# Causal multi-head attention block with layer norm and quantised feed-forward

A Trainium2 kernel in raw Bass, and a series of changes to it. Each change is traced through the code, then its result is given.

`project` normalises the input and stores Q and K as three bf16 parts and V with columns of ones to DRAM. `attend` runs 16 iterations of four heads: the tensor engine computes 40 score steps and their `values` products for one iteration while it interleaves the `max_tile` items, 162 per iteration, for the next (the first `EARLY` for the one after it), and the vector engine reduces those items to row maxima that enter Q as extra rows. Scalar takes exponentials into a ring of `prob` buffers and copies each finished chunk to `ust`; gpsimd masks diagonal blocks; sync loads chunks, stores `u_d`, and brings the row sums back for inversion. `finish` multiplies by the inverses, projects, adds the residual and runs the feed-forward part. Counting semaphores order all of it, several with an initial credit equal to the number of free slots.

## The inputs

The reference program's inputs, by name, type and shape:

~~~text
L0_attn_x: float32 [4, 2048, 256]
L0_attn_Wq: float32 [256, 256]
L0_attn_Wk: float32 [256, 256]
L0_attn_Wv: float32 [256, 256]
L0_attn_Wo: float32 [256, 256]
L0_attn_bo: float32 [256]
L0_ffn_rhs: float32 [256, 256]
~~~

## The kernel

This version passes the check below. Parts that the changes do not touch are left out, as marked.

~~~python
import concourse.bass as bass
from concourse import mybir
from contextlib import ExitStack
F32 = mybir.dt.float32
BF16 = mybir.dt.bfloat16
ALU = mybir.AluOpType
ACT = mybir.ActivationFunctionType
AX = mybir.AxisListType
B, S, D = 4, 2048, 256
H, DH = 16, 16
P = 128
TOK = B * S
CH = 512
NCH = S // CH
TPC = CH // P
KC = D // P
G = 4
NG = H // G
ITS = B * NG
NT = S // P
PARTS = 3
TERMS = [(0, 0), (0, 1), (1, 0), (1, 1), (0, 2), (2, 0)]
ROWS = DH * len(TERMS)
STACK = ROWS + PARTS
NEG = -3.0e38
EPS = 1e-5
MAGIC = 12582912.0
SCALE = float(DH) ** -0.5
def chunk_pairs():
    return [(a, k) for k in reversed(range(NCH)) for a in reversed(range(k, NCH))]
MAX_ITEMS = [(h, a * TPC + t, k) for a, k in chunk_pairs() for t in range(TPC) for h in range(G)]
STEPS = [(c, kb) for c in reversed(range(NCH)) for kb in range(TPC * (c + 1))]
NMAX = len(MAX_ITEMS) + 2
NSTEP = len(STEPS)
LAG = 3
PRING = 5
SPREAD = 35
EARLY = 16
def step_cols(c, kb):
    return max(0, kb - TPC * c) * P
def over_batches(eng, body):
    with eng.Fori(0, B - 1) as b:
        body(b, False)
    body(B - 1, True)
def hold(eng, sem, value, passed):
    eng.wait_ge(sem, value)
    eng.sem_inc(passed, 1)
def build(nc, x, Wq, Wk, Wv, Wo, bo, Wf, out):
    x_t = x.rearrange("b s d -> (b s) d")
    out_t = out.rearrange("b s d -> (b s) d")
    def dram(name, shape, dt):
        return nc.dram_tensor(name, shape, dt, kind="Internal").ap()
    qk_d = [dram("q_parts", (PARTS, B * D, S), BF16), dram("k_parts", (PARTS, B * D, S), BF16)]
    v_d = dram("v_ones", (ITS, P, NT, G * 32), F32)
    u_d = dram("unnormalised", (ITS * G, 32, S), F32)
    r_d = dram("inverse_sums", (ITS * G, S), F32)
    with ExitStack() as ctx:
        passed = {e: ctx.enter_context(nc.semaphore(f"passed_{e}")) for e in ("sp", "pool", "dve")}
        PS = ctx.enter_context(nc.psum_tensor("psum", [P, 8, 512], F32))
        identf = ctx.enter_context(nc.sbuf_tensor("identf", [P, P], F32))
        identb = ctx.enter_context(nc.sbuf_tensor("identb", [P, P], BF16))
        mask = ctx.enter_context(nc.sbuf_tensor("mask", [P, CH], F32))
        eps = ctx.enter_context(nc.sbuf_tensor("eps", [P, 1], F32))
        constants(nc, passed, identf, identb, mask, eps)
        project(nc, passed, x_t, Wq, Wk, Wv, qk_d, v_d, PS, identf, eps)
        attend(nc, passed, qk_d, v_d, u_d, r_d, PS, identb, mask)
        finish(nc, passed, x_t, Wo, bo, Wf, u_d, r_d, out_t, PS, identf, identb, eps)
def constants(nc, passed, identf, identb, mask, eps):
    with ExitStack() as ctx:
        set_ = ctx.enter_context(nc.semaphore("c_set"))
        done = ctx.enter_context(nc.semaphore("c_done"))
        block = ctx.enter_context(nc.Block())
        @block.gpsimd
        def _(pool):
            nc.gpsimd.memset(identf[:], 0.0).then_inc(set_, 1)
            nc.gpsimd.memset(identb[:], 0.0).then_inc(set_, 1)
            nc.gpsimd.memset(mask[:], 0.0).then_inc(set_, 1)
            nc.gpsimd.memset(eps[:], EPS).then_inc(done, 1)
            hold(pool, set_, 3, passed["pool"])
            for m in (identf, identb):
                nc.gpsimd.affine_select(out=m[:], in_=m[:], compare_op=ALU.not_equal, fill=1.0, base=0,
                                        pattern=[[-1, P]], channel_multiplier=1).then_inc(done, 1)
            nc.gpsimd.affine_select(out=mask[:, CH - P:], in_=mask[:, CH - P:], compare_op=ALU.is_ge, fill=NEG,
                                    base=0, pattern=[[-1, P]], channel_multiplier=1).then_inc(done, 1)
            hold(pool, done, 4, passed["pool"])
def project(nc, passed, x_t, Wq, Wk, Wv, qk_d, v_d, PS, identf, eps):
    ctx = ExitStack()
    with ctx:
        def sb(name, shape, dt=F32):
            return ctx.enter_context(nc.sbuf_tensor(name, shape, dt))
        def sem(name):
            return ctx.enter_context(nc.semaphore(name))
# ... lines 93 to 121 left out
        STORES = 2 * PARTS + NG
        block = ctx.enter_context(nc.Block())
        def ahead(b, c, k):
            return b + (c + k) // NCH, (c + k) % NCH
        @block.sync
        def _(sp):
            def load(b, c):
                sp.dma_start(xs[c % 2][:], x_t[bass.ds((b * NCH + c) * CH, CH), :]
                             .rearrange("(t p) d -> p t d", p=P)).then_inc(x_in[c % 2], 16)
            for s in range(2):
                sp.sem_inc(stored[s], 16)
            hold(sp, ones_set, 2, passed["sp"])
            load(0, 0)
            for t, src in zip(w, (Wq, Wk, Wv)):
                sp.dma_start(t[:], src.rearrange("(k p) n -> p k n", p=P)).then_inc(w_in, 16)
            load(0, 1)
            def batch(b, last):
                for c in range(NCH):
                    n, s = b * NCH + c, c % 2
                    if not (last and c + 2 >= NCH):
                        hold(sp, xn_ready, n + 1, passed["sp"])
                        load(*ahead(b, c, 2))
                    hold(sp, lo_ready, n * 2 + 2, passed["sp"])
                    for i in range(2):
                        for p in range(PARTS):
                            sp.dma_start(qk_d[i][p, bass.ds(b * D, D), c * CH:(c + 1) * CH]
                                         .rearrange("(o r) t -> r o t", r=P),
                                         part[s][p][:, i]).then_inc(stored[s], 16)
                    hold(sp, v_staged, n + 2, passed["sp"])
                    for g in range(NG):
                        sp.dma_start(v_d[bass.ds(b * NG + g, 1), :, c * TPC:(c + 1) * TPC, :]
                                     .rearrange("o p k d -> (o p) k d"),
                                     vst[s][:, :, g * G:(g + 1) * G, :].rearrange("p t h d -> p t (h d)")
                                     ).then_inc(stored[s], 16)
            over_batches(sp, batch)
            for s in range(2):
                hold(sp, stored[s], 16 + B * NCH // 2 * 16 * STORES, passed["sp"])
        @block.vector
        def _(dve):
            def layernorm(b, c):
                n, s = b * NCH + c, c % 2
                dve.wait_ge(tposed, n + 1)
                dve.wait_ge(x_in[s], (b * 2 + c // 2 + 1) * 16)
                for t in range(TPC):
                    i = nc.vector.bn_stats(stats[s][:, t, :], xs[s][:, t, :])
                i.then_inc(stats_done, 1)
                hold(dve, stats_done, n + 1, passed["dve"])
                for t in range(TPC):
                    i = nc.vector.bn_aggr(mv[s][:, t, :], stats[s][:, t, :])
                i.then_inc(var_ready, 1)
                dve.wait_ge(std_ready, n + 1)
                nc.vector.reciprocal(rstd[s][:], std[s][:]).then_inc(rstd_ready, 1)
                dve.wait_ge(rstd_ready, n + 1)
                for t in range(TPC):
                    i = nc.vector.tensor_scalar(xn[s][:, t, :], xs[s][:, t, :], mv[s][:, t, 0:1],
                                                rstd[s][:, t:t + 1], ALU.subtract, ALU.mult)
                i.then_inc(xn_ready, 1)
            def split(b, c):
                n, s = b * NCH + c, c % 2
                dve.wait_ge(stored[s], (b * 2 + c // 2) * (16 * STORES) + 16)
                for i in range(2):
                    dve.wait_ge(hi_ready, n * 2 + i + 1)
                    nc.vector.tensor_tensor(rest[s][:, i], PS[:, 2 + 2 * i:4 + 2 * i, :], part[s][0][:, i],
                                            ALU.subtract).then_inc(rest_ready, 1)
                for i in range(2):
                    dve.wait_ge(mid_ready, n * 2 + i + 1)
                    nc.vector.tensor_tensor(part[s][2][:, i], rest[s][:, i], part[s][1][:, i],
                                            ALU.subtract).then_inc(lo_ready, 1)
            for s in range(2):
                nc.vector.memset(vst[s][:, :, :, DH:32], 1.0).then_inc(ones_set, 1)
            dve.sem_inc(rest_ready, 2)
            layernorm(0, 0)
            def batch(b, last):
                for c in range(NCH):
                    if not (last and c + 1 >= NCH):
                        layernorm(*ahead(b, c, 1))
                    split(b, c)
            over_batches(dve, batch)
        @block.scalar
        def _(act):
            def root(b, c):
                n, s = b * NCH + c, c % 2
                act.wait_ge(var_ready, n + 1)
                nc.scalar.activation(std[s][:], mv[s][:, :, 1], ACT.Sqrt, bias=eps[:, 0:1]).then_inc(std_ready, 1)
            def take_xT(b, c):
                n, s = b * NCH + c, c % 2
                act.wait_ge(v_ready, n)
                act.wait_ge(tposed, n + 3)
                nc.scalar.copy(xnT[s][:], PS[:, 0:2, :]).then_inc(xT_ready, 1)
            act.sem_inc(v_staged, 1)
            root(0, 0)
            act.wait_ge(tposed, 3)
            nc.scalar.copy(xnT[0][:], PS[:, 0:2, :]).then_inc(xT_ready, 1)
            def batch(b, last):
                for c in range(NCH):
                    n, s = b * NCH + c, c % 2
                    more = not (last and c + 1 >= NCH)
                    if more:
                        root(*ahead(b, c, 1))
                    act.wait_ge(stored[s], (b * 2 + c // 2) * (16 * STORES) + 16)
                    for i in range(2):
                        act.wait_ge(qk_ready, n * 2 + i + 1)
                        nc.scalar.copy(part[s][0][:, i], PS[:, 2 + 2 * i:4 + 2 * i, :]).then_inc(hi_ready, 1)
                    if more:
                        take_xT(*ahead(b, c, 1))
                    for i in range(2):
                        act.wait_ge(rest_ready, n * 2 + i + 3)
                        nc.scalar.copy(part[s][1][:, i], rest[s][:, i]).then_inc(mid_ready, 1)
                    act.wait_ge(v_ready, n + 2)
                    nc.scalar.copy(vst[s][:, :, :, 0:DH],
                                   PS[:, 6:8, :].rearrange("p b (t h d) -> p (b t) h d", h=H, d=DH)
                                   ).then_inc(v_staged, 1)
            over_batches(act, batch)
        @block.tensor
        def _(pe):
            def transpose(b, c):
                n, s = b * NCH + c, c % 2
                pe.wait_ge(xn_ready, n + 1)
                for f in range(KC):
                    for t in range(TPC):
                        i = nc.tensor.transpose(PS[:, f, t * P:(t + 1) * P], xn[s][:, t, f * P:(f + 1) * P],
                                                identf[:])
                i.then_inc(tposed, 1)
            pe.sem_inc(tposed, 2)
            pe.sem_inc(v_ready, 1)
            transpose(0, 0)
            pe.wait_ge(w_in, 48)
            def batch(b, last):
                for c in range(NCH):
                    n, s = b * NCH + c, c % 2
                    pe.wait_ge(xT_ready, n + 1)
                    for i in range(2):
                        pe.wait_ge(rest_ready, n * 2 + i + 1)
                        for o in range(KC):
                            for k in range(KC):
                                m = nc.tensor.matmul(PS[:, 2 + 2 * i + o, :], w[i][:, k, o * P:(o + 1) * P],
                                                     xnT[s][:, k, :], start=k == 0, stop=k == KC - 1)
                        m.then_inc(qk_ready, 1)
                    if not (last and c + 1 >= NCH):
                        transpose(*ahead(b, c, 1))
                    pe.wait_ge(v_staged, n + 1)
                    for t in range(TPC):
                        for k in range(KC):
                            m = nc.tensor.matmul(PS[:, 6 + t // 2, (t % 2) * D:(t % 2 + 1) * D],
                                                 xnT[s][:, k, t * P:(t + 1) * P], w[2][:, k, :],
                                                 start=k == 0, stop=k == KC - 1)
                    m.then_inc(v_ready, 1)
            over_batches(pe, batch)
def attend(nc, passed, qk_d, v_d, u_d, r_d, PS, identb, mask):
    ctx = ExitStack()
    SN = G * S // P
    with ctx:
        def sb(name, shape, dt=F32):
            return ctx.enter_context(nc.sbuf_tensor(name, shape, dt))
        def sem(name):
            return ctx.enter_context(nc.semaphore(name))
        Q = [sb(f"Q{p}", [STACK, G, S], BF16) for p in range(2)]
        K = [sb(f"K{p}", [STACK, G, S], BF16) for p in range(2)]
        V = [sb(f"V{p}", [P, NT, G * 32]) for p in range(2)]
        prob = [sb(f"prob{s}", [P, G, CH]) for s in range(PRING)]
        ust = [sb(f"ust{s}", [P, CH]) for s in range(2)]
        junk = [sb(f"junk{s}", [P, CH], BF16) for s in range(NCH)]
        pmax = sb("pmax", [P, G, NT, NCH])
        negm = sb("negm", [P, 2, 2 * NT])
        negr = sb("negr", [P, 2, 2 * NT])
        mparts = sb("mparts", [P, 2, PARTS, 2 * NT], BF16)
        sums = sb("sums", [P, SN])
        inv = sb("inv", [P, SN])
        mT = sb("mT", [PARTS * 2 * NT, 2, P], BF16)
        chunk_in = [[sem(f"chunk_in{p}{c}") for c in range(NCH)] for p in range(2)]
        init = sem("init")
        mrows_in = sem("mrows_in")
        sums_in = sem("sums_in")
        inv_ready = sem("inv_ready")
        r_stored = sem("r_stored")
        s_ready = sem("s_ready")
        exp_done = sem("exp_done")
        masked = sem("masked")
        p_free = sem("p_free")
        u_ready = sem("u_ready")
        u_staged = sem("u_staged")
        u_stored = [sem(f"u_stored{s}") for s in range(2)]
        mx_ready = sem("mx_ready")
        mx_free = sem("mx_free")
        comb = sem("comb")
        mp_ready = sem("mp_ready")
        mT_ready = sem("mT_ready")
        LOADS = 2 * len(TERMS) + 1
        COMB = 4
        MROWS = 16 * 2 * PARTS
        block = ctx.enter_context(nc.Block())
        RING, UBANKS = 3, 1
        MRING = 8 - RING - UBANKS
        SB, UB, MB = 0, RING, RING + UBANKS
        NS = NSTEP * G
        def score_slot(p, i):
            return ((1 - p) * NS + i) % RING
        def last_user(p, i):
            n = (1 - p) * NS + i
            back = next(b for b in range(1, 2 * RING) if (n - b) % (2 * NS) % RING == score_slot(p, i))
            return i - back
        def max_slot(p, k):
            assert 2 * NMAX % MRING == 0
            return MB + (p * NMAX + k) % MRING
        def iterations(eng, body, pairs=ITS // 2 - 1):
            body(0, 0)
            with eng.Fori(0, pairs) as j:
                body(j, 1)
                body(j + 1, 0)
            for it in range(2 * pairs + 1, ITS):
                body(it // 2, it % 2)
        def exists(j, p, k):
            return not isinstance(j, int) or 0 <= 2 * j + p + k < ITS
        def before(j, p):
            return (j, 0) if p == 1 else (j - 1, 1)
        def after(j, p):
            return (j, 1) if p == 0 else (j + 1, 0)
        @block.sync
        def _(sp):
            def load(j, p, c):
                it = j * 2 + p
                cols = slice(c * CH, (c + 1) * CH)
                for st, i in ((Q[p], 0), (K[p], 1)):
                    for t, term in enumerate(TERMS):
                        sp.dma_start(st[t * DH:(t + 1) * DH, :, cols],
                                     qk_d[i][term[i], bass.ds(it * (G * DH), G * DH), cols]
                                     .rearrange("(h d) t -> d h t", d=DH)).then_inc(chunk_in[p][c], 16)
                sp.dma_start(V[p][:, c * TPC:(c + 1) * TPC, :],
                             v_d[bass.ds(it, 1), :, c * TPC:(c + 1) * TPC, :]
                             .rearrange("o p k d -> (o p) k d")).then_inc(chunk_in[p][c], 16)
            def max_rows(j, p):
                it = j * 2 + p
                hold(sp, mT_ready, it + 1, passed["sp"])
                for a in range(2):
                    for i in range(PARTS):
                        sp.dma_start(Q[p][ROWS + i:ROWS + i + 1, 2 * a:2 * a + 2, :]
                                     .rearrange("p h (q n) -> p (h q) n", n=P),
                                     mT[i * 2 * NT:(i + 1) * 2 * NT, a, :]).then_inc(mrows_in, 16)
            def sums_to(it):
                for s in range(2):
                    hold(sp, u_stored[s], it * 32 + 48, passed["sp"])
                sp.dma_start(sums[:], u_d[bass.ds(it * G, G), DH, :].rearrange("h (a n) -> h a n", n=SN)
                             ).then_inc(sums_in, 16)
            def inverses_from(it):
                hold(sp, inv_ready, it + 1, passed["sp"])
                sp.dma_start(r_d[bass.ds(it * G, G), :].rearrange("h (a n) -> (h a) n", n=SN),
                             inv[:]).then_inc(r_stored, 16)
            sp.sem_inc(r_stored, 16)
            for s in range(2):
                sp.sem_inc(u_stored[s], 16)
            for p in range(2):
                for c in reversed(range(NCH)):
                    load(0, p, c)
            max_rows(0, 0)
            def body(j, p):
                it = j * 2 + p
                for ci, c in enumerate(reversed(range(NCH))):
                    hold(sp, u_staged, it * NCH + ci + 3, passed["sp"])
                    sp.dma_start(u_d[bass.ds(it * G, G), :, c * CH:(c + 1) * CH].rearrange("h r t -> (h r) t"),
                                 ust[ci % 2][:]).then_inc(u_stored[ci % 2], 16)
                    if exists(j, p, 2):
                        load(j + 1, p, c)
                    if ci == 0 and exists(j, p, -1):
                        inverses_from(it - 1)
                    if ci == 1 and exists(j, p, 1):
                        max_rows(*after(j, p))
                sums_to(it)
            iterations(sp, body, ITS // 2 - 2)
            inverses_from(ITS - 1)
            hold(sp, r_stored, ITS * 16 + 16, passed["sp"])
        @block.tensor
        def _(pe):
            def max_tile(j, p, k):
                it = j * 2 + p
                pe.wait_ge(mx_free, it * NMAX + k + 1)
                bank = PS[:, max_slot(p, k), :]
                if k >= len(MAX_ITEMS):
                    a = k - len(MAX_ITEMS)
                    if a == 0:
                        pe.wait_ge(mp_ready, it + 1)
                    nc.tensor.transpose(bank.bitcast(BF16)[0:PARTS * 2 * NT, 0:P],
                                        mparts[:, a].rearrange("p x q -> p (x q)"), identb[:]
                                        ).then_inc(mx_ready, 1)
                    return
                h, qt, kc = MAX_ITEMS[k]
                if k % (G * TPC) == 0:
                    for c in {qt // TPC, kc}:
                        pe.wait_ge(chunk_in[p][c], (j + 1) * (16 * LOADS))
                n = CH if kc < qt // TPC else (qt % TPC + 1) * P
                nc.tensor.matmul(bank[:, 0:n], Q[p][0:ROWS, h, qt * P:(qt + 1) * P],
                                 K[p][0:ROWS, h, kc * CH:kc * CH + n], start=True, stop=True
                                 ).then_inc(mx_ready, 1)
            def values(j, p, k):
                it = j * 2 + p
                c, kb = STEPS[k]
                lo = step_cols(c, kb)
                ci = NCH - 1 - c
                if kb == 0:
                    pe.wait_ge(u_staged, it * NCH + ci + 3 - UBANKS)
                pe.wait_ge(exp_done, it * NS + (k + 1) * G + RING)
                if kb >= TPC * c:
                    pe.wait_ge(masked, it * NT + ci * TPC + kb - TPC * c + 1)
                last = kb == TPC * (c + 1) - 1
                for h in range(G):
                    m = nc.tensor.matmul(PS[32 * h:32 * h + 32, UB + ci % UBANKS, lo:CH], V[p][:, kb, 32 * h:32 * h + 32],
                                         prob[k % PRING][:, h, 0:CH - lo], start=kb == 0, stop=last,
                                         skip_group_check=True)
                m.then_inc(p_free, 1)
            cols = [CH - step_cols(*s) for s in STEPS]
            cost = [70 + (CH if k < q // TPC else (q % TPC + 1) * P) for h, q, k in MAX_ITEMS]
            upto = [EARLY + sum(sum(cost[EARLY:n + 1]) * sum(cols[:SPREAD]) <= sum(cost[EARLY:]) * sum(cols[:k + 1])
                                for n in range(EARLY, len(cost))) for k in range(NSTEP)]
            def body(j, p):
                it = j * 2 + p
                nj, np_ = after(j, p)
                more = exists(j, p, 1)
                early = list(range(EARLY)) if exists(j, p, 2) else []
                pe.wait_ge(mrows_in, it * MROWS + MROWS)
                if not more:
                    for c in range(NCH):
                        pe.wait_ge(chunk_in[p][c], (j + 1) * (16 * LOADS))
                done = EARLY
                for k, (c, kb) in enumerate(STEPS):
                    todo = list(range(done, upto[k])) if more else []
                    done = upto[k]
                    if more and k == SPREAD + 1:
                        todo += range(len(MAX_ITEMS), NMAX)
                    todo = [(nj, np_, i) for i in todo]
                    if k > SPREAD + 1:
                        n = -(-len(early) // (NSTEP - k))
                        todo += [(j + 1, p, i) for i in early[:n]]
                        early = early[n:]
                    lo = step_cols(c, kb)
                    for h in range(G):
                        i = k * G + h
                        pe.wait_ge(exp_done, it * NS + last_user(p, i) + 1 + RING)
                        nc.tensor.matmul(PS[:, SB + score_slot(p, i), 0:CH - lo], K[p][:, h, kb * P:(kb + 1) * P],
                                         Q[p][:, h, c * CH + lo:(c + 1) * CH], start=True, stop=True
                                         ).then_inc(s_ready, 1)
                        if todo:
                            max_tile(*todo.pop(0))
                        if h == 1:
                            if k >= LAG:
                                values(j, p, k - LAG)
                            elif exists(j, p, -1):
                                values(*before(j, p), NSTEP + k - LAG)
                    for i in todo:
                        max_tile(*i)
                if not more:
                    for k in range(NSTEP - LAG, NSTEP):
                        values(j, p, k)
            pe.sem_inc(p_free, PRING)
            pe.wait_ge(init, 3)
            for k in range(NMAX):
                max_tile(0, 0, k)
            for k in range(EARLY):
                max_tile(0, 1, k)
            iterations(pe, body, ITS // 2 - 2)
        @block.scalar
        def _(act):
            act.sem_inc(exp_done, RING)
            act.sem_inc(u_staged, 2)
            ends = [k for k, (c, kb) in enumerate(STEPS) if kb == TPC * (c + 1) - 1]
            def take(j, p, ci):
                it = j * 2 + p
                act.wait_ge(p_free, it * NSTEP + PRING + ends[ci] + 1)
                act.wait_ge(u_stored[ci % 2], it * 32 + ci // 2 * 16 + 16)
                nc.scalar.copy(ust[ci % 2][:], PS[:, UB + ci % UBANKS, :]).then_inc(u_staged, 1)
            def body(j, p):
                it = j * 2 + p
                for k, (c, kb) in enumerate(STEPS):
                    n = CH - step_cols(c, kb)
                    act.wait_ge(p_free, it * NSTEP + k + 1)
                    for h in range(G):
                        i = k * G + h
                        act.wait_ge(s_ready, it * NS + i + 1)
                        nc.scalar.activation(prob[k % PRING][:, h, 0:n], PS[:, SB + score_slot(p, i), 0:n],
                                             ACT.Exp, scale=SCALE).then_inc(exp_done, 1)
                    if k - LAG in ends:
                        take(j, p, ends.index(k - LAG))
                    if k == LAG - 1 and exists(j, p, -1):
                        take(*before(j, p), NCH - 1)
                if not exists(j, p, 1):
                    take(j, p, NCH - 1)
            iterations(act, body)
        @block.gpsimd
        def _(pool):
            for p in range(2):
                nc.gpsimd.memset(K[p][ROWS:STACK, :, :], 1.0).then_inc(init, 1)
            def body(j, p):
                it = j * 2 + p
                for k, (c, kb) in enumerate(STEPS):
                    if kb < TPC * c:
                        continue
                    hold(pool, exp_done, it * NS + (k + 1) * G + RING, passed["pool"])
                    d = prob[k % PRING][:, :, 0:P]
                    nc.gpsimd.affine_select(out=d, in_=d, compare_op=ALU.is_ge, fill=0.0, base=0,
                                            pattern=[[0, G], [1, P]], channel_multiplier=-1).then_inc(masked, 1)
            iterations(pool, body)
        @block.vector
        def _(dve):
            def invert(it):
                dve.wait_ge(sums_in, it * 16 + 16)
                dve.wait_ge(r_stored, it * 16 + 16)
                nc.vector.reciprocal(inv[:], sums[:]).then_inc(inv_ready, 1)
            def maxima(j, p, sums_of=None):
                it = j * 2 + p
                n_diag = 0
                for k, (h, qt, kc) in enumerate(MAX_ITEMS):
                    if sums_of is not None and k == len(MAX_ITEMS) // 2:
                        invert(sums_of)
                    if kc < qt // TPC:
                        dve.wait_ge(mx_ready, it * NMAX + k + 1)
                    else:
                        hold(dve, mx_ready, it * NMAX + k + 1, passed["dve"])
                    bank = PS[:, max_slot(p, k), :]
                    o = pmax[:, h, qt, kc:kc + 1]
                    if kc < qt // TPC:
                        nc.vector.tensor_reduce(o, bank, axis=AX.X, op=ALU.max).then_inc(mx_free, 1)
                    else:
                        n = (qt % TPC + 1) * P
                        nc.vector.tensor_tensor_reduce(out=junk[n_diag % len(junk)][:, 0:n], in0=bank[:, 0:n],
                                                       in1=mask[:, CH - n:CH], scale=1.0, scalar=NEG, op0=ALU.add,
                                                       op1=ALU.max, accum_out=o).then_inc(mx_free, 1)
                        n_diag += 1
                dve.wait_ge(mx_free, it * NMAX + len(MAX_ITEMS) + MRING)
                neg = negm[:].rearrange("p a q -> p (a q)")
                nc.vector.tensor_reduce(neg, pmax[:].rearrange("p h q c -> p (h q) c"), axis=AX.X, op=ALU.max,
                                        negate=True).then_inc(comb, 1)
                dve.wait_ge(comb, it * COMB + 1)
                nc.vector.tensor_copy(mparts[:, :, 0, :], negm[:]).then_inc(comb, 1)
                dve.wait_ge(comb, it * COMB + 2)
                nc.vector.tensor_tensor(negr[:], negm[:], mparts[:, :, 0, :], ALU.subtract).then_inc(comb, 1)
                dve.wait_ge(comb, it * COMB + 3)
                nc.vector.tensor_copy(mparts[:, :, 1, :], negr[:]).then_inc(comb, 1)
                dve.wait_ge(comb, it * COMB + 4)
                nc.vector.tensor_tensor(mparts[:, :, 2, :], negr[:], mparts[:, :, 1, :],
                                        ALU.subtract).then_inc(mp_ready, 1)
                if exists(j, p, -1):
                    dve.wait_ge(mrows_in, it * MROWS)
                for a in range(2):
                    k = len(MAX_ITEMS) + a
                    dve.wait_ge(mx_ready, it * NMAX + k + 1)
                    i = nc.vector.tensor_copy(mT[:, a, :],
                                              PS[:, max_slot(p, k), :].bitcast(BF16)[0:PARTS * 2 * NT, 0:P])
                    i.then_inc(mx_free, 1)
                dve.wait_ge(mx_free, it * NMAX + NMAX + MRING)
                dve.sem_inc(mT_ready, 1)
            dve.sem_inc(mx_free, MRING)
            nc.vector.memset(pmax[:], NEG).then_inc(init, 1)
            dve.wait_ge(init, 3)
            maxima(0, 0)
            def body(j, p):
                prev = j * 2 + p - 1 if exists(j, p, -1) else None
                if exists(j, p, 1):
                    maxima(*after(j, p), sums_of=prev)
                else:
                    invert(prev)
            iterations(dve, body)
            invert(ITS - 1)
def finish(nc, passed, x_t, Wo, bo, Wf, u_d, r_d, out_t, PS, identf, identb, eps):
    ctx = ExitStack()
    with ctx:
        def sb(name, shape, dt=F32):
            return ctx.enter_context(nc.sbuf_tensor("f_" + name, shape, dt))
        def sem(name):
            return ctx.enter_context(nc.semaphore("f_" + name))
# ... lines 589 to 646 left out
        LOADS = 1 + 2 * KC
        YB, TB, ZB = 0, 4, 6
        block = ctx.enter_context(nc.Block())
        def steps(eng, step, peeled=1):
            for c in range(NCH):
                step(-1, c)
            with eng.Fori(0, B - peeled) as b:
                for c in range(NCH):
                    step(b, c)
            for b in range(B - peeled, B):
                for c in range(NCH):
                    step(b, c)
        def ahead(b, c, k, do):
            b2, c2 = b + (c + k) // NCH, (c + k) % NCH
            if not isinstance(b2, int) or 0 <= b2 < B:
                do(b2, c2)
        @block.sync
        def _(sp):
            def load(b, c):
                n, s = b * NCH + c, c % 4
                hold(sp, x1_ready, n + 1, passed["sp"])
                hold(sp, y_ready, n + 1, passed["sp"])
                for o in range(KC):
                    heads = bass.ds(b * H + o * (P // DH), P // DH)
                    sp.dma_start(us[s][:, o, :], u_d[heads, 0:DH, c * CH:(c + 1) * CH]).then_inc(x_in[s], 16)
                    src = r_d[heads, c * CH:(c + 1) * CH].unsqueeze(1).to_broadcast([P // DH, DH, CH])
                    sp.dma_start(rs[s][:, o, :], src).then_inc(x_in[s], 16)
                sp.dma_start(xs[s][:], x_t[bass.ds(n * CH, CH), :]
                             .rearrange("(t p) d -> p t d", p=P)).then_inc(x_in[s], 16)
            def store(b, c):
                n, s = b * NCH + c, c % 2
                hold(sp, yo_ready, n + 5, passed["sp"])
                sp.dma_start(out_t[bass.ds(n * CH, CH), :].rearrange("(t p) d -> p t d", p=P),
                             yo[s][:]).then_inc(out_done[s], 16)
            sp.dma_start(wf[:], Wf.rearrange("(k p) n -> p k n", p=P)).then_inc(w_in, 16)
            sp.dma_start(bo_in[:], bo.rearrange("(o n) -> o n", o=1)).then_inc(w_in, 16)
            for s in range(2):
                sp.sem_inc(out_done[s], 16)
            load(0, 0)
            sp.dma_start(wo[:], Wo.rearrange("(k p) n -> p k n", p=P)).then_inc(w_in, 16)
            load(0, 1)
            hold(sp, bo_parts, 8, passed["sp"])
            sp.dma_start(bo3[:], bo_row[:].rearrange("o p h n -> o p (h n)")).then_inc(bo3_in, 16)
            def step(b, c):
                ahead(b, c, 0, store)
                ahead(b, c, 6, load)
            steps(sp, step, peeled=2)
            for s in range(2):
                hold(sp, out_done[s], 16 + B * NCH // 2 * 16, passed["sp"])
        @block.gpsimd
        def _(pool):
            def divide(b, c):
                n = b * NCH + c
                hold(pool, x_in[c % 4], (b + 1) * (16 * LOADS), passed["pool"])
                hold(pool, y_ready, n + 1, passed["pool"])
                nc.gpsimd.tensor_tensor(oT[c % 2][:], us[c % 4][:], rs[c % 4][:], ALU.mult).then_inc(oT_ready, 1)
            def residual(b, c):
                n, s = b * NCH + c, c % 2
                hold(pool, tmp_ready, n + 2, passed["pool"])
                hold(pool, out_done[s], (b * 2 + c // 2) * 16 + 16, passed["pool"])
                nc.gpsimd.tensor_tensor(yo[s][:], tmp[s][:], x1[c % 4][:], ALU.add).then_inc(yo_ready, 1)
            pool.sem_inc(oT_ready, 2)
            pool.sem_inc(yo_ready, 4)
            def step(b, c):
                ahead(b, c, 4, divide)
                ahead(b, c, 0, residual)
            steps(pool, step)
        @block.tensor
        def _(pe):
            def out_proj_half(b, c, second=False):
                n, s = b * NCH + c, c % 2
                if not second:
                    pe.wait_ge(x1_ready, n + 3)
                bank = PS[:, YB + 2 * s + second, :]
                nc.tensor.matmul(bank, ones3[:], bo3[:], start=True, stop=False,
                                 skip_group_check=True)
                if not second:
                    pe.wait_ge(oT_ready, n + 3)
                for t in range(2):
                    for k in range(KC):
                        m = nc.tensor.matmul(bank[:, t * D:(t + 1) * D],
                                             oT[s][:, k, (2 * second + t) * P:(2 * second + t + 1) * P], wo[:, k, :],
                                             start=False, stop=k == KC - 1, skip_group_check=True)
# ... lines 730 to 770 left out
            def step(b, c):
                ahead(b, c, 0, transpose)
                ahead(b, c, 3, out_proj_half)
                ahead(b, c, 0, ffn)
                ahead(b, c, 3, lambda b, c: out_proj_half(b, c, True))
            steps(pe, step)
        @block.scalar
        def _(act):
            def root(b, c):
                n, s = b * NCH + c, c % 4
                act.wait_ge(var_ready, n + 1)
                nc.scalar.activation(std[s][:], mv[s][:, :, 1], ACT.Sqrt, bias=eps[:, 0:1]).then_inc(std_ready, 1)
            def normalise(b, c):
                n, s = b * NCH + c, c % 4
                act.wait_ge(shift_ready, n + 1)
                for t in range(TPC):
                    i = nc.scalar.activation(hn[c % 2][:, t, :], x1[s][:, t, :], ACT.Identity,
                                             scale=rstd[s][:, t:t + 1], bias=shift[s][:, t:t + 1])
                i.then_inc(hn_ready, 1)
            def over_scale(b, c):
                n, s = b * NCH + c, c % 4
                act.wait_ge(inv_ready, n + 1)
                for t in range(TPC):
                    i = nc.scalar.activation(hq[c % 2][:, t, :], hn[c % 2][:, t, :], ACT.Copy,
                                             scale=inv[s][:, t:t + 1])
                i.then_inc(hq_ready, 1)
            def take_hT(b, c):
                n, s = b * NCH + c, c % 2
                act.wait_ge(hT_ps, n + 1)
                nc.scalar.copy(hT[s][:].rearrange("p k t -> p (k t)"),
                               PS[:, TB, :].bitcast(BF16)).then_inc(hT_ready, 1)
            act.sem_inc(hT_ready, 1)
            def step(b, c):
                ahead(b, c, 0, take_hT)
                ahead(b, c, 2, root)
                ahead(b, c, 1, over_scale)
                ahead(b, c, 2, normalise)
            steps(act, step)
        @block.vector
        def _(dve):
# ... lines 811 to 841 left out
            dve.wait_ge(wt, 6)
            nc.vector.tensor_scalar(wqT[:], wfT[:], MAGIC, None, ALU.subtract).then_inc(wt, 1)
            dve.wait_ge(wpe, 3)
            nc.vector.tensor_copy(wq[:].rearrange("p k n -> p (k n)"), PS[:, ZB, :].bitcast(BF16)[:, 0:KC * D]
# ... lines 846 to 848 left out
            def add_x(b, c):
# ... lines 850 to 859 left out
                i.then_inc(stats_done, 1)
                hold(dve, stats_done, n + 1, passed["dve"])
                for t in range(TPC):
                    i = nc.vector.bn_aggr(mv[s][:, t, :], stats[c % 2][:, t, :])
                i.then_inc(var_ready, 1)
            def one_over_std(b, c):
                n, s = b * NCH + c, c % 4
                dve.wait_ge(std_ready, n + 1)
                nc.vector.reciprocal(rstd[s][:], std[s][:]).then_inc(rstd_ready, 1)
                dve.wait_ge(rstd_ready, n + 1)
                nc.vector.scalar_tensor_tensor(out=shift[s][:], in0=mv[s][:, :, 0], scalar=-1.0, in1=rstd[s][:],
                                               op0=ALU.mult, op1=ALU.mult).then_inc(shift_ready, 1)
# ... lines 872 to 881 left out
            def integers(b, c):
                n, s = b * NCH + c, c % 2
                dve.wait_ge(hq_ready, n + 1)
                nc.vector.tensor_scalar(hr[s][:], hq[s][:], MAGIC, MAGIC - 127.0, ALU.add, ALU.max
                                        ).then_inc(rounded, 1)
                dve.wait_ge(rounded, n + 1)
                nc.vector.tensor_scalar(hi[s][:], hr[s][:], MAGIC + 127.0, MAGIC, ALU.min, ALU.subtract
                                        ).then_inc(hi_ready, 1)
# ... lines 890 to 898 left out
            def step(b, c):
                ahead(b, c, 2, add_x)
                ahead(b, c, 1, row_scales)
                ahead(b, c, 2, one_over_std)
                ahead(b, c, 0, scaled)
                ahead(b, c, 1, integers)
            steps(dve, step)
_INS = ['L0_attn_x', 'L0_attn_Wq', 'L0_attn_Wk', 'L0_attn_Wv', 'L0_attn_Wo', 'L0_attn_bo', 'L0_ffn_rhs']
def kernel(**inputs):
# ... lines 908 to 913 left out
    for name in _INS:
        a = _np.ascontiguousarray(inputs[name])
        arrays[f"in_{name}"] = a
        args.append(nc.dram_tensor(f"in_{name}", a.shape, _mybir.dt.from_np(a.dtype), kind="ExternalInput").ap())
    out = nc.dram_tensor("out_0", (B, S, D), F32, kind="ExternalOutput").ap()
# ... lines 919 to 922 left out
~~~

## The check

Each version is built for the chip and then run in the instruction-level simulator with its race detector on. The run must end, and the outputs must be finite and agree with the reference within bounds. A version can fail by a data race (a PSUM bank conflict among them), a semaphore race, a deadlock, NaN or inf, wrong values, a read of memory that it has not written, or a refusal by the build. The simulator fills memory that was never written with NaN and refuses most reads of bytes that still belong to an earlier tile.

## Change 1, to the kernel above

~~~diff
--- before.py
+++ after.py
@@ -528,7 +528,7 @@
                 it = j * 2 + p
                 n_diag = 0
                 for k, (h, qt, kc) in enumerate(MAX_ITEMS):
-                    if sums_of is not None and k == len(MAX_ITEMS) // 2:
+                    if sums_of is not None and k == len(MAX_ITEMS) * 5 // 8:
                         invert(sums_of)
                     if kc < qt // TPC:
                         dve.wait_ge(mx_ready, it * NMAX + k + 1)
~~~

The change moves the vector engine's `invert(sums_of)` inside `maxima` from half of `MAX_ITEMS` to five eighths. Two things are to be checked: whether `max_tile` can supply every item ahead of the new point without depending on work that sync issues only after `inverses_from`, and whether `sums` and `inv` are each overwritten only after their previous contents have been read.

`len(MAX_ITEMS) * 5 // 8` is 160 * 5 // 8 = 100, so `invert(it - 1)` now stands between items 99 and 100 of iteration `it + 1`. `upto[18]` is 98 and `upto[19]` is 102, so the tensor engine issues item 99 in step 19 of iteration `it`. The `chunk_in` loads for `it + 1` and `max_rows` for `it` were issued in body `it - 1`. Step 19 also runs `values` of step 16, which needs `u_staged` at `it * 4 + 3`, the first take; that take needs `u_stored[0]` at `it * 32 + 16`, a count `sums_to(it - 1)` had already held for. `sums_in` comes from that same `sums_to`. The new point is reached without anything behind `inverses_from(it - 1)`.

`sums_to(it)` closes body `it`, after `inverses_from(it - 1)` held `inv_ready` at `it`, which the reciprocal reading `sums` increments. `invert(it)` waits for `r_stored` at `it * 16 + 16`: the initial 16 plus `it` completed stores of `inv`. Both buffers are read before they are rewritten.

Verdict: it passes the check.

Result: the version passed the check.

## Change 2, on top of change 1

~~~diff
--- before.py
+++ after.py
@@ -32,10 +32,10 @@
 STEPS = [(c, kb) for c in reversed(range(NCH)) for kb in range(TPC * (c + 1))]
 NMAX = len(MAX_ITEMS) + 2
 NSTEP = len(STEPS)
-LAG = 3
-PRING = 5
+LAG = 2
+PRING = 4
 SPREAD = 35
-EARLY = 16
+EARLY = 24
 def step_cols(c, kb):
     return max(0, kb - TPC * c) * P
 def over_batches(eng, body):
@@ -358,8 +358,7 @@
                                      .rearrange("p h (q n) -> p (h q) n", n=P),
                                      mT[i * 2 * NT:(i + 1) * 2 * NT, a, :]).then_inc(mrows_in, 16)
             def sums_to(it):
-                for s in range(2):
-                    hold(sp, u_stored[s], it * 32 + 48, passed["sp"])
+                hold(sp, r_stored, it * 16 + 16, passed["sp"])
                 sp.dma_start(sums[:], u_d[bass.ds(it * G, G), DH, :].rearrange("h (a n) -> h a n", n=SN)
                              ).then_inc(sums_in, 16)
             def inverses_from(it):
@@ -382,11 +381,18 @@
                     if exists(j, p, 2):
                         load(j + 1, p, c)
                     if ci == 0 and exists(j, p, -1):
-                        inverses_from(it - 1)
-                    if ci == 1 and exists(j, p, 1):
-                        max_rows(*after(j, p))
-                sums_to(it)
+                        for s in range(2):
+                            hold(sp, u_stored[s], it * 32 + 16, passed["sp"])
+                        sums_to(it - 1)
+                    if ci == 1:
+                        if exists(j, p, -1):
+                            inverses_from(it - 1)
+                        if exists(j, p, 1):
+                            max_rows(*after(j, p))
             iterations(sp, body, ITS // 2 - 2)
+            for s in range(2):
+                hold(sp, u_stored[s], 16 + ITS * NCH // 2 * 16, passed["sp"])
+            sums_to(ITS - 1)
             inverses_from(ITS - 1)
             hold(sp, r_stored, ITS * 16 + 16, passed["sp"])
         @block.tensor
@@ -476,7 +482,7 @@
                 max_tile(0, 0, k)
             for k in range(EARLY):
                 max_tile(0, 1, k)
-            iterations(pe, body, ITS // 2 - 2)
+            iterations(pe, body)
         @block.scalar
         def _(act):
             act.sem_inc(exp_done, RING)
~~~

The change resets `LAG`, `PRING` and `EARLY`, issues `sums_to` and `inverses_from` later on sync, makes `sums_to` wait on `r_stored`, and gives the tensor engine the default `iterations` count. Two things are to be checked: whether every early `max_tile` that the tensor loop issues has a matching load counted in `chunk_in`, and whether every `sums_to` follows completion of the `u_d` stores it reads.

`iterations(pe, body)` takes `pairs` = 7, so the `Fori` covers iterations 1 to 14. Inside it `j` is no int and `exists(j, p, 2)` is true, so iteration 14 also gets `early` items, for `(j + 1, p)` = (8, 0). Sync keeps `ITS // 2 - 2` = 6 and peels iteration 14, where `exists(7, 0, 2)` tests 16 < 16 and issues no load. `chunk_in[0][3]` therefore ends at 8 loads * 13 * 16 = 1664. Early items start at step 37: after head 0's score, `max_tile(8, 0, 0)` waits for 9 * 208 = 1872.

The tensor engine stays there. Scalar lacks head 1's score of step 37; the third take (`ends[2]` = 35, plus `LAG` 2) follows that step, so `u_staged` stays at 60 while sync needs 14 * 4 + 2 + 3 = 61. No queue can add a ninth load: deadlock.

Each `sums_to(it - 1)` does follow holds on both `u_stored` at `it * 32 + 16`, the initial 16 plus two stores per iteration, so that place is sound.

Verdict: it deadlocks.

Result: the version deadlocked.

~~~text
DeadlockException: Deadlock detected!
simulate(): machine quiescent with 8 timeline(s) still parked — deadlock:
  The program has branches, so an instruction said to be still to come may never run.
  Core 0: PE is stuck at I-6260 (Matmult, kernel.py:417): chunk_in03 (Sem128) is 1664 and must be >= 1872. Everything found on this core that adds to it has run; SP I-1666 (DMACopy, kernel.py:349) is the last in program order.
  Core 0: PL is stuck at I-9539 (EventSemaphore, just before kernel.py:524): exp_done (Sem139) is 2392 and must be >= 2395. ACT I-7377 (Activation, kernel.py:504) adds 1 on each pass of its loop, and ACT is stuck in that loop at I-8893; 479 more instructions would add to it.
[cut]
~~~

## Change 3, to the kernel above

~~~diff
--- before.py
+++ after.py
@@ -32,10 +32,10 @@
 STEPS = [(c, kb) for c in reversed(range(NCH)) for kb in range(TPC * (c + 1))]
 NMAX = len(MAX_ITEMS) + 2
 NSTEP = len(STEPS)
-LAG = 3
-PRING = 5
+LAG = 2
+PRING = 4
 SPREAD = 35
-EARLY = 16
+EARLY = 24
 def step_cols(c, kb):
     return max(0, kb - TPC * c) * P
 def over_batches(eng, body):
~~~

The change lowers `LAG` to 2 and `PRING` to 4, and raises `EARLY` to 24. Two things are to be checked: whether `p_free` lets `exp` rewrite a `prob` buffer only after the `values` call that reads it, without a circular wait, and whether the early `max_tile` items, now reaching a second chunk pair, find their `chunk_in` loads issued in time.

`p_free` starts at `PRING` = 4 and gains 1 on the last head's matmul of each `values`; the Trainium skill, "TensorE: Matmul & The Clock Gate", has matmuls complete in program order. Exponentials of step k wait for `it * NSTEP + k + 1`, hence for `values` through step k - 4, the last reader of `prob[k % 4]`; 40 % 4 = 0 keeps the slots aligned across iterations. `values` of k - 4 is issued in step k - 2 after two scores, which need exponentials of step k - 3 or older. Every wait points backwards, so no circle forms.

`EARLY` = 24 covers the 16 items of pair (3, 3) and eight of (3, 2), eight each in steps 37, 38 and 39. Item 16, in step 39, needs chunks 3 and 2. Sync issues chunk 2 after the second take, which scalar makes after step 27 + 2 = 29, and ahead of `max_rows`. The `inverses_from` before it needs item 79, issued by step 15 (`upto[15]` = 89). Both loads are issued without needing step 39.

Verdict: it passes the check.

Result: the version passed the check.

## Change 4, to the kernel above

~~~diff
--- before.py
+++ after.py
@@ -382,11 +382,18 @@
                     if exists(j, p, 2):
                         load(j + 1, p, c)
                     if ci == 0 and exists(j, p, -1):
-                        inverses_from(it - 1)
-                    if ci == 1 and exists(j, p, 1):
-                        max_rows(*after(j, p))
-                sums_to(it)
+                        for s in range(2):
+                            hold(sp, u_stored[s], it * 32 + 16, passed["sp"])
+                        sums_to(it - 1)
+                    if ci == 1:
+                        if exists(j, p, -1):
+                            inverses_from(it - 1)
+                        if exists(j, p, 1):
+                            max_rows(*after(j, p))
             iterations(sp, body, ITS // 2 - 2)
+            for s in range(2):
+                hold(sp, u_stored[s], 16 + ITS * NCH // 2 * 16, passed["sp"])
+            sums_to(ITS - 1)
             inverses_from(ITS - 1)
             hold(sp, r_stored, ITS * 16 + 16, passed["sp"])
         @block.tensor
~~~

The change moves `sums_to` for an iteration behind the next iteration's first `u_d` store, and `inverses_from` behind its second. Two things are to be checked: whether the tensor engine can reach the work that the first `take` needs while `invert`, at half of `MAX_ITEMS`, holds back `mx_free`, and whether the `u_stored` waits at `it * 32 + 16` cover all the previous iteration's stores.

`invert` stands before item 80, and `mx_free` starts at 4. In iteration 1 the vector engine handles items of iteration 2 and stops in `invert(0)` with `mx_free` at 4 + 324 + 80 = 408. Costs of 74592 are spread over 16000 columns; steps 0 to 15 hold 7424, so `upto[15]` is 82, and `upto[16]` is 89. In step 16 item 82 follows head 0's score and 83 head 1's; item 84, after head 2's, waits for 324 + 84 + 1 = 409. Head 3's score is never issued, so scalar finds `s_ready` at 160 + 67 = 227 and needs 228. The first take follows step 15 + 3 = 18, so `u_staged` stays at 2 + 4 = 6. Sync needs 7 before its first store, and only behind that store issues `sums_to(0)`, which `invert(0)` awaits. The circle is closed.

The `u_stored` waits are sound: the first take already required `u_stored[0]` at `it * 32 + 16`, and on `u_stored[1]` only earlier iterations' stores have been issued. The deadlock stands regardless.

Verdict: it deadlocks.

Result: the version deadlocked.

~~~text
DeadlockException: Deadlock detected!
simulate(): machine quiescent with 8 timeline(s) still parked — deadlock:
  Core 0: ACT waits for PE, PE waits for DVE, DVE waits for SP, SP waits for ACT.
  The program has branches, so an instruction said to be still to come may never run.
  Core 0: ACT is stuck at I-9431 (Activation, kernel.py:505): s_ready (Sem138) is 227 and must be >= 228. PE I-3238 (Matmult, kernel.py:465) adds 1 on each pass of its loop, and PE is stuck in that loop at I-3913; 799 more instructions would add to it.
  Core 0: PE is stuck at I-3913 (Matmult, kernel.py:418): mx_free (Sem147) is 408 and must be >= 409. DVE I-15268 (ISA, kernel.py:550) adds 1 on each pass of its loop, and DVE is stuck in that loop at I-12508; 323 more instructions would add to it.
[cut]
~~~

## Change 5, on top of change 3

~~~diff
--- before.py
+++ after.py
@@ -280,7 +280,7 @@
         V = [sb(f"V{p}", [P, NT, G * 32]) for p in range(2)]
         prob = [sb(f"prob{s}", [P, G, CH]) for s in range(PRING)]
         ust = [sb(f"ust{s}", [P, CH]) for s in range(2)]
-        junk = [sb(f"junk{s}", [P, CH], BF16) for s in range(NCH)]
+        junk = [sb(f"junk{s}", [P, CH], BF16) for s in range(3)]
         pmax = sb("pmax", [P, G, NT, NCH])
         negm = sb("negm", [P, 2, 2 * NT])
         negr = sb("negr", [P, 2, 2 * NT])
@@ -358,8 +358,7 @@
                                      .rearrange("p h (q n) -> p (h q) n", n=P),
                                      mT[i * 2 * NT:(i + 1) * 2 * NT, a, :]).then_inc(mrows_in, 16)
             def sums_to(it):
-                for s in range(2):
-                    hold(sp, u_stored[s], it * 32 + 48, passed["sp"])
+                hold(sp, r_stored, it * 16 + 16, passed["sp"])
                 sp.dma_start(sums[:], u_d[bass.ds(it * G, G), DH, :].rearrange("h (a n) -> h a n", n=SN)
                              ).then_inc(sums_in, 16)
             def inverses_from(it):
@@ -382,11 +381,18 @@
                     if exists(j, p, 2):
                         load(j + 1, p, c)
                     if ci == 0 and exists(j, p, -1):
-                        inverses_from(it - 1)
-                    if ci == 1 and exists(j, p, 1):
-                        max_rows(*after(j, p))
-                sums_to(it)
+                        for s in range(2):
+                            hold(sp, u_stored[s], it * 32 + 16, passed["sp"])
+                        sums_to(it - 1)
+                    if ci == 1:
+                        if exists(j, p, -1):
+                            inverses_from(it - 1)
+                        if exists(j, p, 1):
+                            max_rows(*after(j, p))
             iterations(sp, body, ITS // 2 - 2)
+            for s in range(2):
+                hold(sp, u_stored[s], 16 + ITS * NCH // 2 * 16, passed["sp"])
+            sums_to(ITS - 1)
             inverses_from(ITS - 1)
             hold(sp, r_stored, ITS * 16 + 16, passed["sp"])
         @block.tensor
@@ -476,7 +482,7 @@
                 max_tile(0, 0, k)
             for k in range(EARLY):
                 max_tile(0, 1, k)
-            iterations(pe, body, ITS // 2 - 2)
+            iterations(pe, body)
         @block.scalar
         def _(act):
             act.sem_inc(exp_done, RING)
@@ -528,7 +534,7 @@
                 it = j * 2 + p
                 n_diag = 0
                 for k, (h, qt, kc) in enumerate(MAX_ITEMS):
-                    if sums_of is not None and k == len(MAX_ITEMS) // 2:
+                    if sums_of is not None and k == len(MAX_ITEMS) * 5 // 8:
                         invert(sums_of)
                     if kc < qt // TPC:
                         dve.wait_ge(mx_ready, it * NMAX + k + 1)
@@ -540,7 +546,7 @@
                         nc.vector.tensor_reduce(o, bank, axis=AX.X, op=ALU.max).then_inc(mx_free, 1)
                     else:
                         n = (qt % TPC + 1) * P
-                        nc.vector.tensor_tensor_reduce(out=junk[n_diag % len(junk)][:, 0:n], in0=bank[:, 0:n],
+                        nc.vector.tensor_tensor_reduce(out=junk[n_diag % 3][:, 0:n], in0=bank[:, 0:n],
                                                        in1=mask[:, CH - n:CH], scale=1.0, scalar=NEG, op0=ALU.add,
                                                        op1=ALU.max, accum_out=o).then_inc(mx_free, 1)
                         n_diag += 1
~~~

The change cuts `junk` to three buffers, delays `sums_to`, `inverses_from` and `invert`, makes `sums_to` wait on `r_stored`, and gives the tensor engine the default `iterations` count. Two things are to be checked: whether each `junk` buffer's earlier write is known complete before its reuse, and whether every `max_tile` issued inside the tensor loop has its `chunk_in` count reached.

`junk[n_diag % 3]` gives items 0 and 3 of `maxima(0, 0)`, both in diagonal pair (3, 3), the same buffer `junk[0]`. Item 3 holds for `mx_ready` at 4. The tensor engine's item 3 waits for `mx_free` at 4, which `dve.sem_inc(mx_free, MRING)` supplies alone, so this chain carries no completion of any vector item. Item 4, needing 5, is the first to carry item 0's. In general the wait for item k covers items through k - 4, while reuse within a diagonal pair is now three items apart. Queue order does not fill the gap: the Trainium skill, "VectorE: DVE Perf Modes", says the gap between instructions is no visibility fence. The second write to `junk[0]` is a data race. `junk` is scratch and only `accum_out=o` is used, so this overlap would not harm results on a chip.

`iterations(pe, body)` holds a second fault: iteration 14 runs inside the `Fori`, so its early items want `chunk_in[0][3]` at 9 * 208 = 1872, while eight loads give 1664. That lies thirteen loop bodies on; the race comes at the fourth vector item, before `body(0, 0)`.

Verdict: it fails with a data race.

Result: the version failed with a data race.

~~~text
RaceCondition: Single-core race (core 0)
WRITE(junk0) without proper synchronization with prior op WRITE(junk0) which is DVE instruction #276, but this WRITE is only synchronized with DVE instructions through #275.
Prior Instruction I-9608 : DVE TENSOR_TENSOR_REDUCE_ADD_MAX out=[dt.bfloat16@junk0_set:[[512, 128], [1, 128]], dt.float32@pmax_set+51:[[256, 128], [1, 1]]] in=[dt.float32@psum_set+2048:[[4096, 128], [1, 128]], dt.float32@mask_set+384:[[512, 128], [1, 128]], -300000000000000000000000000000000000000, 1] isa_opcode=174 verify=True op_name=TENSOR_TENSOR_REDUCE_ADD_MAX rd1_en=True subdim=0 shape=CustomDveShape.TTSS imm2=0.0 row=1 perf_max=0 stateful=False 
[cut]
~~~

## Change 6, on top of change 1

~~~diff
--- before.py
+++ after.py
@@ -534,7 +534,7 @@
                         dve.wait_ge(mx_ready, it * NMAX + k + 1)
                     else:
                         hold(dve, mx_ready, it * NMAX + k + 1, passed["dve"])
-                    bank = PS[:, max_slot(p, k), :]
+                    bank = PS[:, MB + k % RING, :]
                     o = pmax[:, h, qt, kc:kc + 1]
                     if kc < qt // TPC:
                         nc.vector.tensor_reduce(o, bank, axis=AX.X, op=ALU.max).then_inc(mx_free, 1)
~~~

The change makes the vector engine choose the bank of each item in `maxima` by `MB + k % RING` in place of `max_slot(p, k)`. Two things are to be checked: whether that bank is the one `max_tile` wrote for the same `p` and `k`, and whether each `mx_free` increment still releases the bank that the tensor engine will write after waiting for it.

`max_tile` writes `MB + (p * NMAX + k) % MRING`, with `MB` = 4 and `MRING` = 4; the vector engine now reads `MB + k % RING`, with `RING` = 3. For p = 0, items 0, 1 and 2 agree on banks 4, 5 and 6. Item 3 of iteration 0 is written to bank 7 but read from bank 4, so the banks part at the fourth item.

`mx_free` starts at 4, and item 4 waits for 5, which item 0's reduction supplies. The tensor engine takes that as permission to write bank 4 + 4 % 4 = 4. The vector engine, at item 3, has held only for `mx_ready` at 4, which covers matmuls 0 to 3. Its read of bank 4 and the matmul of item 4 into bank 4 are thus unordered. The Trainium skill, "PSUM — Partial Sum Buffer", makes any two engines on one bank and quadrant at the same time a collision, whatever the bytes; here both span all partitions. The increments release banks by item number while the reader sits in another bank, so the check meets a race at item 3.

Verdict: it fails with a data race.

Result: the version failed with a data race.

~~~text
PsumBankConflict: PSUM bank conflict (core 0): DVE READ(psum) and the earlier PE WRITE(psum) both use PSUM bank 4, partitions 0-31, and nothing orders them: the earlier instruction is PE instruction #389 and engine DVE is only synchronized with PE instructions through #388. Two engines may not access one 2048-byte PSUM bank within the same 32-partition quadrant at the same time, reads included and whether or not their bytes overlap (here partitions 0-127 on PE and 0-127 on DVE): the bank is one single-ported RAM per partition and the hardware does not arbitrate. On trn2 the NEFF runs to completion and NRT reports TRAINIUM_NC_ERROR_TYPE_PSUM_COLLISION (NRT_EXEC_COMPLETED_WITH_ERR, code 1004), a colliding read can return corrupted data and a colliding Activation or DVE write is mostly dropped; measured for every pairing of a PE write, an Activation read or write and a DVE read or write in one block, clean across quadrants and across banks. Order the two with a semaphore wait, or put them on different banks. (neuron-cc's scheduler fences such pairs, in a pass concourse does not run; Tile serializes the accesses to each PSUM bank.)
[cut]
~~~

## Change 7, on top of change 3

~~~diff
--- before.py
+++ after.py
@@ -382,11 +382,18 @@
                     if exists(j, p, 2):
                         load(j + 1, p, c)
                     if ci == 0 and exists(j, p, -1):
-                        inverses_from(it - 1)
-                    if ci == 1 and exists(j, p, 1):
-                        max_rows(*after(j, p))
-                sums_to(it)
+                        for s in range(2):
+                            hold(sp, u_stored[s], it * 32 + 16, passed["sp"])
+                        sums_to(it - 1)
+                    if ci == 1:
+                        if exists(j, p, -1):
+                            inverses_from(it - 1)
+                        if exists(j, p, 1):
+                            max_rows(*after(j, p))
             iterations(sp, body, ITS // 2 - 2)
+            for s in range(2):
+                hold(sp, u_stored[s], 16 + ITS * NCH // 2 * 16, passed["sp"])
+            sums_to(ITS - 1)
             inverses_from(ITS - 1)
             hold(sp, r_stored, ITS * 16 + 16, passed["sp"])
         @block.tensor
@@ -528,7 +535,7 @@
                 it = j * 2 + p
                 n_diag = 0
                 for k, (h, qt, kc) in enumerate(MAX_ITEMS):
-                    if sums_of is not None and k == len(MAX_ITEMS) // 2:
+                    if sums_of is not None and k == len(MAX_ITEMS) * 5 // 8:
                         invert(sums_of)
                     if kc < qt // TPC:
                         dve.wait_ge(mx_ready, it * NMAX + k + 1)
~~~

The change moves `sums_to` behind the next iteration's first `u_d` store, `inverses_from` behind its second, and `invert` to five eighths of `MAX_ITEMS`. Two things are to be checked: whether `mx_free` lets the tensor engine reach the scores and `values` that the first `take` needs before `invert` completes, and whether the `u_stored` waits cover all of the previous iteration's stores.

`mx_free` starts at 4, so with the vector engine stopped in `invert` before item 100 (160 * 5 // 8) the tensor engine may issue items through 103. The first take comes after the exponentials of step `ends[0]` + `LAG` = 15 + 2 = 17, and needs `values` of step 15, issued in step 17. With `EARLY` = 24, costs of 69936 are spread over 16000 columns; steps 0 to 17 hold 8448, a budget of 36926. Items 24 to 97 cost 36924, so `upto[17]` is 98. Item 97 lies below the limit; the take happens, `u_staged` reaches `it * 4 + 3`, and sync goes on to `sums_to(it - 1)`.

Each `u_stored` starts at 16 and gains two stores of 16 per iteration, so `it * 32 + 16` counts every store through `it - 1`. The new iteration's first store adds to `u_stored[0]`, but its take had already waited for `it * 32 + 16` there. On `u_stored[1]` nothing newer has been issued. After the loop, 16 + 512 = 528 covers iteration 15.

Verdict: it passes the check.

Result: the version passed the check.

## Change 8, on top of change 7

~~~diff
--- before.py
+++ after.py
@@ -358,8 +358,7 @@
                                      .rearrange("p h (q n) -> p (h q) n", n=P),
                                      mT[i * 2 * NT:(i + 1) * 2 * NT, a, :]).then_inc(mrows_in, 16)
             def sums_to(it):
-                for s in range(2):
-                    hold(sp, u_stored[s], it * 32 + 48, passed["sp"])
+                hold(sp, r_stored, it * 16 + 16, passed["sp"])
                 sp.dma_start(sums[:], u_d[bass.ds(it * G, G), DH, :].rearrange("h (a n) -> h a n", n=SN)
                              ).then_inc(sums_in, 16)
             def inverses_from(it):
~~~

The change replaces the two `u_stored` waits inside `sums_to` with one wait on `r_stored`. Two things are to be checked: whether each call of `sums_to` is preceded by `u_stored` waits that cover every `u_d` row it reads, and whether `r_stored` can reach `it * 16 + 16` from stores that sync has already issued when it waits there.

`sums_to(it - 1)` is called in body `it` directly after holds on both `u_stored` at `it * 32 + 16`. The removed holds asked for `(it - 1) * 32 + 48`, the same number. The last call, `sums_to(ITS - 1)`, follows holds at 16 + 512 = 528, equal to 15 * 32 + 48. These counts are the initial 16 plus two stores of 16 per iteration on each semaphore; the four stores cover the four 512-column ranges of all 32 rows, row `DH` included. The first store of the new iteration cannot stand in for an older one on `u_stored[0]`, since its take waited there for `it * 32 + 16`.

The new hold in `sums_to(it - 1)` asks for `(it - 1) * 16 + 16`, which is 16 * it. `r_stored` starts at 16 and `inverses_from(0)` to `inverses_from(it - 2)` add 16 each; the last of them was issued at `ci == 1` of body `it - 1`. For `it` = 1 the initial 16 is enough. At the end 256 needs fifteen stores, the fifteenth issued in body 15. In `sums_to` sync waits only on DMAs already issued.

Verdict: it passes the check.

Result: the version passed the check.
